# A change to a kernel

A Trainium2 kernel in raw Bass. Each change is traced through the code before it is run; then its result is given, and at the end why.

## The inputs

The reference program's inputs, by name, type and shape:

~~~text
r_x: float32 [1024, 2048]
ids: int32 [1024, 4]
tbl_0: float32 [1000000, 4]
tbl_1: float32 [10000, 4]
tbl_2: float32 [10000, 4]
tbl_3: float32 [100000, 4]
W_top1: float32 [2560, 512]
b_top1: float32 [512]
W_top2: float32 [512, 256]
b_top2: float32 [256]
W_top3: float32 [256, 1]
L0_rec_er_W1: float32 [2048, 2048]
L0_rec_er_b1: float32 [2048]
L0_rec_er_g1: float32 [2048]
L0_rec_er_be1: float32 [2048]
L0_rec_er_W2: float32 [2048, 2048]
L0_rec_er_b2: float32 [2048]
L0_rec_ei_W1: float32 [2048, 2048]
L0_rec_ei_b1: float32 [2048]
L0_rec_ei_g1: float32 [2048]
L0_rec_ei_be1: float32 [2048]
L0_rec_ei_W2: float32 [2048, 2048]
L0_rec_ei_b2: float32 [2048]
L0_rec_Wq_r: float32 [512, 512]
L0_rec_bq_r: float32 [512]
L0_rec_Wq_i: float32 [512, 512]
L0_rec_bq_i: float32 [512]
L0_rec_Wk_r: float32 [512, 512]
L0_rec_bk_r: float32 [512]
L0_rec_Wk_i: float32 [512, 512]
L0_rec_bk_i: float32 [512]
L0_rec_Wv_r: float32 [512, 512]
L0_rec_bv_r: float32 [512]
L0_rec_Wv_i: float32 [512, 512]
L0_rec_bv_i: float32 [512]
L0_rec_Wo_r: float32 [512, 512]
L0_rec_bo_r: float32 [512]
L0_rec_Wo_i: float32 [512, 512]
L0_rec_bo_i: float32 [512]
L0_rec_int_Wr: float32 [4, 512, 512]
L0_rec_int_Wi: float32 [4, 512, 512]
L0_rec_meas_Mr: float32 [512, 512]
L0_rec_meas_Mi: float32 [512, 512]
L0_rec_post_W: float32 [512, 512]
L0_rec_post_b: float32 [512]
L0_rec_post_g: float32 [512]
L0_rec_post_be: float32 [512]
~~~

## The kernel

This version passes the check below. Parts that the changes do not touch are left out, as marked.

~~~python
from contextlib import ExitStack
import concourse.bass as bass
import concourse.mybir as mybir
F32 = mybir.dt.float32
F32R = mybir.dt.float32r
BF16 = mybir.dt.bfloat16
U32 = mybir.dt.uint32
ACT = mybir.ActivationFunctionType
ALU = mybir.AluOpType
AX = mybir.AxisListType
P = 128
TOK = 1024
# ... lines 13 to 19 left out
TT = TOK // P
PARTITION = 224 * 1024 - 32
BT = 64
GB = P // N
SB = 8
KI = IN // P
KD = D // P
# ... lines 27 to 31 left out
TR = 8
COL_B2 = 4 * KI
COL_BC = 4 * KI + 2 * MT
COL_PG = COL_BC + 8 * KD
# ... lines 36 to 41 left out
def split3(mm, out, ahi, alo, bhi, blo, first, last, **more):
    mm(out, ahi, bhi, start=first, stop=False, **more)
    mm(out, ahi, blo, start=False, stop=False, **more)
    return mm(out, alo, bhi, start=False, stop=last, **more)
def zeroth(c):
    return isinstance(c, int) and c == 0
class Stage:
    def __init__(self, nc, tag):
        self.nc, self.tag, self.ctx, self.sems = nc, tag, ExitStack(), []
    def sb(self, name, shape, dt=F32):
        return self.ctx.enter_context(self.nc.sbuf_tensor(f"{self.tag}_{name}", shape, dt))
# ... lines 53 to 56 left out
    def sem(self, name):
        made = self.ctx.enter_context(self.nc.semaphore(f"{self.tag}_{name}"))
        self.sems.append(made)
        return made
# ... lines 61 to 63 left out
def phase_first_layers(nc, g):
    s = Stage(nc, "a")
    R, RW, HW = 3, 4, 256
    NM = 7
    X_OF = (((0, 0), (0, 1)), ((1, 0), (1, 1)), ((0, 0),), ((1, 1),), ((0, 1), (1, 1)), ((0, 0), (1, 1)), ((1, 0), (0, 0)))
# ... lines 69 to 92 left out
    with s.ctx:
        quads = (g.xraw, g.c11, g.c21, g.c22)
        x, wraw = g.x_all, g.w_ring
        hst = g.c21[:, :, :].rearrange("p a (b f) -> p (a b) f", b=2)
        hl = g.c11[:, :, :].rearrange("p (a b) (c f) -> p a (b c) f", a=2, c=4)
        hi = s.sb("hi", [P, R, 3 * W], F32R)
        lo = s.sb("lo", [P, R, 3 * W], F32R)
# ... lines 100 to 108 left out
        w_loaded = g.ring_in
# ... lines 110 to 207 left out
        def _(act):
# ... lines 209 to 216 left out
            def normalise(br, half, t):
                act.wait_ge(shift_done, 2 * br + half + 1)
                i = br * TT + half * TH + t
                for q in (2 * half, 2 * half + 1):
                    ins = act.activation(quads[q][:, t, :], quads[q][:, t, :], ACT.Identity, bias=shift[:, i:i + 1],
                                         scale=g.rstd[:, i:i + 1])
                ins.then_inc(normed, 1)
# ... lines 224 to 233 left out
            for st in range(STEPS):
# ... lines 235 to 241 left out
                else:
                    act.wait_ge(x_loaded[k], 32)
                    xs = x_block(k, *X_OF[m][0])
# ... lines 245 to 267 left out
            for j in range(2):
                src = g.h_scr[0, :, :, j * HW:j * HW + HW]
                act.dma_start(hl[:, j, :, :], src.rearrange("t p f -> p t f")).then_inc(g.h_loaded[j], 16)
        @block.vector
        def _(dve):
# ... lines 273 to 289 left out
            def low(st):
# ... lines 291 to 302 left out
                xs = sums[:, st % 2, 0:W] if len(X_OF[m]) == 2 else x_block(k, *X_OF[m][0])
# ... lines 304 to 325 left out
            def statistics(br, m, t):
                q = FINAL[m]
                dve.wait_ge(c_made, added(br * NM + m) + len(INTO[m]) * (t + 1))
                for c in range(2):
                    i = (quad_chunk(br, q) + c) * TT + quad_rows(q) + t
                    dve.bn_stats(g.stats[:, i:i + 1, :], quads[q][:, t, c * W:(c + 1) * W]).then_inc(stats_done, 1)
# ... lines 332 to 373 left out
        def _(pe):
            def pair(st, t):
                br, m, k = parts(st)
                p, r = br * NM + m, st % R
                if k == 0 and p > 0:
                    pe.wait_ge(c_made, added(p - 1) + len(INTO[(p - 1) % NM]) * (t + 1))
                rows = slice(t * P, (t + 1) * P)
                for c in range(2):
                    f = slice((1 + c) * W, (2 + c) * W)
                    ins = split3(pe.matmul, g.ps[:, 2 * t + c, :], hi[:, r, rows], lo[:, r, rows], hi[:, r, f], lo[:, r, f],
                                 k == 0 and FRESH[m], k == KH - 1, skip_group_check=not FRESH[m])
                if k == KH - 1:
                    ins.then_inc(bank_full, 1)
                elif t == TH - 1:
                    ins.then_inc(used, 1)
# ... lines 389 to 413 left out
def phase_second_layers(nc, g):
    s = Stage(nc, "b")
    R, RW, HW = 3, 4, 256
# ... lines 417 to 446 left out
    with s.ctx:
        quads = (g.xraw, g.c11, g.c21, g.c22)
        gr, wraw = g.x_all, g.w_ring
        hl = g.c11[:, :, :].rearrange("p (a b) (c f) -> p a (b c) f", a=2, c=4)
        hi = s.sb("hi", [P, R, 3 * W], F32R)
        lo = s.sb("lo", [P, R, 3 * W], F32R)
# ... lines 453 to 455 left out
        w_loaded, base = g.ring_in, g.ring_base
# ... lines 457 to 464 left out
        turned = s.sem("turned")
        gelu_done = s.sem("gelu_done")
        s_hi = s.sem("s_hi")
        s_split = s.sem("s_split")
# ... lines 469 to 491 left out
        def _(sp):
# ... lines 493 to 506 left out
            for st in range(ALL):
# ... lines 508 to 511 left out
                for i, (a, b) in enumerate(W_OF[m]):
# ... lines 513 to 516 left out
                    src = second_piece(g, br, k + KH * b, 4 * a + (0 if p is None else 2 * p), cs)
# ... lines 518 to 523 left out
            for e in range(2):
                for h in range(2):
                    src = g.s_scr[e, h].rearrange("c p k n b -> p c (k n b)")[:, 0:BT // GB, :]
                    sp.dma_start(sx[:, e, h, :, :, :].bitcast(F32).rearrange("p g k c -> p g (k c)"), src).then_inc(g.x_loaded[e], 16)
        @block.gpsimd
        def _(pool):
            def store(br, m):
                q = FINAL[m]
                done = br * 4 * len(FINAL) + 4 * list(FINAL).index(m)
                a, j = q // 2, q % 2
                for i in range(4):
                    for h, ready, src, sent in ((0, s_hi, shi[:, i % 2, :], st_hi[i % 2]), (1, s_split, quarter(q, i), st_lo[q])):
                        pool.wait_ge(ready, done + i + 1)
                        c = CT * j + 4 * i
                        dst = g.s_scr[br, h, c:c + 4, :, 2 * a:2 * a + 2].rearrange("c p k n b -> p c (k n b)")
                        pool.dma_start(dst, (src.bitcast(F32) if h == 0 else src).rearrange("p (c x) -> p c x", c=4)).then_inc(sent, 16)
# ... lines 540 to 546 left out
        def _(act):
# ... lines 548 to 558 left out
            def load_h(br, j):
                src = g.h_scr[br * 4 + j // 2, :, :, (j % 2) * HW:(j % 2) * HW + HW]
                act.dma_start(hl[:, j % 2, :, :], src.rearrange("t p f -> p t f")).then_inc(h_loaded[j % 2], 16)
            def gelu(br, kt):
# ... lines 563 to 567 left out
                act.activation(gr[:, place(kt), :], g.ps[:, bank:bank + 2, :].rearrange("p a n -> p (a n)"), ACT.Gelu,
                               bias=g.cols[:, (2 * br + 1) * KI + kt:(2 * br + 1) * KI + kt + 1],
                               scale=g.cols[:, 2 * br * KI + kt:2 * br * KI + kt + 1]).then_inc(gelu_done, 1)
# ... lines 571 to 742 left out
        def _(pe):
# ... lines 744 to 771 left out
            def pair(st, t):
                br, m, p, k = parts(st)
                for f in (2 * t, 2 * t + 1):
                    if k == 0:
                        if m == 1 and f >= TH:
                            pe.wait_ge(c_made, begun(br, 1) - TH + (f - TH + 1))
                        elif m == 1:
                            pe.wait_ge(gelu_done, (br + 1) * KI)
                        elif m == 2:
                            pe.wait_ge(c_made, begun(br, 1) + f + 1)
                        else:
                            pe.wait_ge(c_made, begun(br, m - 1) + len(INTO[m - 1]) * (t + 1))
                    ins = product(st % R, f, f, k == 0, k == KH - 1, FRESH[m])
                    if k == KH - 1 and m == 1:
                        ins.then_inc(bank_full, 1)
                if k == KH - 1 and m > 1:
                    ins.then_inc(bank_full, 1)
                elif k < KH - 1 and t == TH - 1:
                    ins.then_inc(used, 1)
            for st in range(ALL):
# ... lines 792 to 805 left out
                elif not (m == 2 and k == KH - 1):
                    pe.wait_ge(split, st + 1)
                    for t in range(TH):
                        pair(st, t)
def phase_states(nc, g):
    s = Stage(nc, "s")
    NB = TOK // BT
    C = N * BT
    NG = BT // GB
    GH = NG * 2
    SG = GB // SB
    SC = N * SB
    NP = 8 * KD
    M_Q, M_K, M_V, M_O = 0, 2, 4, 6
    LAST_B = NB - 1
    LAST = TT - 1
    LEAST = 1e-34
    FLOOR = 2e-38
# ... lines 824 to 829 stand in the diff
        wraw = g.wraw
        turns = ExitStack()
        def sb_t(name, shape, dt=F32):
            return turns.enter_context(nc.sbuf_tensor(f"t_{name}", shape, dt))
# ... lines 834 to 866 left out
        sqr = s.sb("sqr", [P, 2, W])
# ... lines 868 to 874 left out
        def f32(ap):
            return ap.bitcast(F32)
# ... lines 877 to 882 stand in the diff
        zhi, zlo = whi[:, 25, :], wlo[:, 25, :]
        rhi, rlo = whi[:, 26, :], wlo[:, 26, :]
        z = sqi[:, 0, :]
        yt, yj = sqi[:, 1, 0:TOP2], sqi[:, 1, TOP2:]
        def turned(t, x):
            w = 18 + 3 * (t % 2) + x
            return whi[:, w, :], wlo[:, w, :]
# ... lines 890 to 917 left out
        w_loaded, w_hi, w_split = g.w_loaded, g.w_hi, g.w_split
# ... lines 919 to 923 left out
        multiplied = s.sem("multiplied")
# ... lines 925 to 928 left out
        newton = s.sem("newton")
        unit = s.sem("unit")
        chain = s.sem("chain")
# ... lines 932 to 937 stand in the diff
        folded = s.sem("folded")
        len_done = s.sem("len_done")
        len_inv = s.sem("len_inv")
        scaled = s.sem("scaled")
        stored = s.sem("stored")
        row_in = s.sem("row_in")
# ... lines 944 to 952 stand in the diff
        a_turned = s.sem("a_turned")
        a_hi = s.sem("a_hi")
# ... lines 955 to 985 left out
        M_RESTS = 2 * KD
        def rests(n):
            return n - min(max(n - 2 * NP, 0), M_RESTS)
        def last_home(i):
            return (ohi, olo)[i // 2][:, :, :, :].rearrange("p k e c -> p (k e c)")[:, (i % 2) * 2 * W:(i % 2 + 1) * 2 * W]
        def bcol(mat, m, rows=slice(0, P)):
# ... lines 992 to 1000 left out
                body(b, False)
        def last(b):
# ... lines 1003 to 1009 stand in the diff
            return tt[:, 0, :]
        @block.sync
# ... lines 1012 to 1018 stand in the diff
            def load_s(b, e):
                for h in range(2):
                    src = g.s_scr[e, h].rearrange("c p k n b -> p c (k n b)")[:, bass.ds(b * NG, NG), :]
                    sp.dma_start(sx[:, e, h, :, :, :].bitcast(F32).rearrange("p g k c -> p g (k c)"),
                                 src).then_inc(x_loaded[e], 16)
            def store_a(b):
                for m in range(KD):
                    sp.wait_ge(t_split, b * 8 + (2 * m + 2))
                    for e in range(2):
                        for h, t in enumerate((thi, tlo)):
# ... lines 1029 to 1050 left out
            def load(t, n):
                if not zeroth(t) or n >= 2:
                    sp.wait_ge(multiplied, t * 8 + (2 * n - 2))
                for half in range(P // BT):
                    src = g.a_scr[bass.ds(t * (P // BT) + half, 1), n].rearrange("o p v k t -> p (o v k) t")
                    sp.dma_start(ax[:, n % 2, :, :, half * BT:(half + 1) * BT].bitcast(F32).rearrange(
                        "p v k t -> p (v k) t"), src).then_inc(a_loaded[n % 2], 16)
            def store(t):
                sp.wait_ge(scaled, t + 1)
                sp.dma_start(g.sup_scr[bass.ds(t, 1)].rearrange("o p a n -> p (o a n)"),
                             sup[:, :, :].rearrange("p a n -> p (a n)")).then_inc(stored, 16)
# ... lines 1062 to 1099 left out
            load(LAST, 3)
            store(LAST - 2)
            sp.wait_ge(multiplied, LAST * 8 + 6)
# ... lines 1103 to 1108 left out
            sp.wait_ge(multiplied, LAST * 8 + 8)
# ... lines 1110 to 1112 left out
                piece(i)
            store(LAST - 1)
            sup_back(3)
# ... lines 1116 to 1124 stand in the diff
            done = g.out.rearrange("(t p) o -> p (t o)", p=P)
            sp.wait_ge(y_done, LAST)
            sp.dma_start(done[:, 0:LAST], y[:, 0:LAST], allow_slow_non_contiguous=True).then_inc(out_done, 16)
            sp.wait_ge(y_done, TT)
            sp.dma_start(done[:, LAST:TT], y[:, LAST:TT], allow_slow_non_contiguous=True).then_inc(out_done, 16)
            sp.wait_ge(out_done, 32)
        @block.gpsimd
        def _(pool):
            def fold(t):
                pool.wait_ge(folded, t * 2 + 1)
                if not isinstance(t, int) or t < LAST:
                    pool.wait_ge(newton, t * 2 + 3)
                pool.wait_ge(stored, t * 16)
                pool.tensor_tensor(sup[:, :, :], cs[:, :, 2, :], cs[:, :, 3, :], ALU.add).then_inc(folded, 1)
            for i in range(4):
                for h, ready, src, sent in ((0, last_hi, f32(last_home(i)), g.st_hi[i % 2]), (1, last_split, g.c22[:, i, :], g.st_lo[3])):
# ... lines 1141 to 1143 left out
                    pool.dma_start(dst, src.rearrange("p (c x) -> p c x", c=4)).then_inc(sent, 16)
# ... lines 1145 to 1147 left out
            for t in range(TT):
                pool.wait_ge(projected, (t + 2) * 8 + 5)
                for f, tbl in enumerate((g.tbl_0, g.tbl_1, g.tbl_2, g.tbl_3)):
                    pool.indirect_dma_start(
                        out=emb[:, t, f * N:(f + 1) * N], out_offset=None, in_=tbl,
                        in_offset=bass.IndirectOffsetOnAxis(ap=ids[:, t, f:f + 1].bitcast(U32), axis=0)).then_inc(emb_in, 16)
# ... lines 1154 to 1162 stand in the diff
            def q_evac(b, m):
                if not isinstance(b, int) or 4 * b + m >= 2:
                    act.wait_ge(scored, b * 4 + (m - 1))
# ... lines 1166 to 1171 left out
            def t_square(b, m):
# ... lines 1173 to 1175 left out
                act.activation(sq[:, :, :, :].rearrange("p a g c -> p (a g c)"), b_sc[:, m % 2, 0:2 * GH * SC],
                               ACT.Square).then_inc(t_squared, 1)
# ... lines 1178 to 1210 left out
            def pieces(i0, i1):
                for i in range(i0, i1):
                    act.wait_ge(w_loaded[i % TR], 16 * (i // TR + 1))
                    act.activation(whi[:, i % NP, :], wraw[:, i % NP, :], ACT.Copy).then_inc(w_hi, 1)
# ... lines 1215 to 1248 left out
            def negate(t, n):
# ... lines 1250 to 1252 left out
                for h in range(2):
                    act.activation(ng[:, n % 2, h, :, :], f32(ax[:, n % 2, 2 + h, :, :]), ACT.Copy,
                                   scale=-1.0).then_inc(negated, 1)
# ... lines 1256 to 1286 left out
            def length(t):
                act.wait_ge(folded, t * 2 + 2)
                if isinstance(t, int) and t == LAST:
                    junk = cs[:, 0, 0:2, :]
                else:
                    junk = sqi[:, :, :]
                    act.wait_ge(mag_done, t * 4 + 8)
                    act.wait_ge(newton, t * 2 + 4)
                act.activation(junk, sup[:, :, :], ACT.Square, accum_out=nrm[:, 0:1]).then_inc(len_done, 1)
                act.wait_ge(len_done, t * 2 + 1)
                act.activation(nrm[:, 1:2], nrm[:, 0:1], ACT.Sqrt, bias=g.tiny[:, :]).then_inc(len_done, 1)
            def scale(t):
                act.wait_ge(len_inv, t + 1)
                act.activation(sup[:, :, :], sup[:, :, :], ACT.Copy, scale=nrm[:, 2:3]).then_inc(scaled, 1)
            def body(t, first):
# ... lines 1302 to 1312 left out
                if not first:
                    length(t - 1)
                begin(t, 0, 2)
                if not first:
# ... lines 1317 to 1334 stand in the diff
            def amp_high(t):
                act.wait_ge(a_turned, t + 1)
                if t >= 1:
                    act.wait_ge(posted, t)
                act.activation(ahi, g.ps[:, B_POST, :], ACT.Copy).then_inc(a_hi, 1)
# ... lines 1340 to 1342 left out
            def gelu(t):
# ... lines 1344 to 1346 left out
                else:
                    act.wait_ge(newton, 2 * TT)
                for k in range(KD):
                    act.activation(z[:, k * P:(k + 1) * P], g.ps[:, B_TOP1, k * P:(k + 1) * P], ACT.Gelu,
                                   bias=g.cols[:, COL_PBE + k:COL_PBE + k + 1],
                                   scale=g.cols[:, COL_PG + k:COL_PG + k + 1]).then_inc(z_done, 1)
# ... lines 1353 to 1355 left out
                act.activation(zhi, z, ACT.Copy).then_inc(z_hi, 1)
# ... lines 1357 to 1371 left out
            pieces(NP + 4, NP + 2 * KD)
# ... lines 1373 to 1375 left out
            pieces(NP + 2 * KD, NP + 3 * KD)
            t_high(LAST_B, 2)
            t_high(LAST_B, 3)
            pieces(NP + 3 * KD, NP + 4 * KD)
            negate(0, 1)
            pieces(NP + 4 * KD, 2 * NP)
            act.wait_ge(k_made, 2)
            negate(0, 2)
            body(0, True)
            with act.Fori(1, LAST) as t:
# ... lines 1386 to 1417 stand in the diff
                if 0 <= e - 2 < TT:
                    gelu(e - 2)
                if 0 <= e - 3 < TT:
                    relu(e - 3)
# ... lines 1422 to 1433 stand in the diff
                if not isinstance(b, int) or 4 * b + m >= 2:
                    dve.wait_ge(scored, b * 4 + (m - 1))
                dve.wait_ge(projected, b * 8 + (2 * m + 2))
                for h in range(2):
                    for e, part, at_half, sign in K_PARTS:
                        ins = dve.tensor_scalar(ks[half(at_half), m % 2, h, part, :], b_k[half(h), m % 2, e * C:(e + 1) * C],
                                                bcol(M_K + e, m, half(h)), float(sign), ALU.add, ALU.mult)
                    ins.then_inc(k_read[h], 1)
            def pick(b, m):
# ... lines 1443 to 1445 left out
                dve.tensor_tensor(m2[:, :, :], sq[:, 0, :, :], sq[:, 1, :, :], ALU.add).then_inc(t_summed, 1)
                terms = m2[:, :, :].rearrange("p g (n b) -> p (g n) b", n=N)
                dve.wait_ge(t_summed, b * 4 + (m + 1))
                dve.tensor_tensor(terms, terms, same[:, :].unsqueeze(1).to_broadcast([P, GH * N, SB]), ALU.mult).then_inc(stepped, 1)
# ... lines 1450 to 1452 left out
                dve.tensor_reduce(mg2[:, m, :, :].rearrange("p g n -> p (g n)"), terms, AX.X, ALU.add).then_inc(picked, 1)
# ... lines 1454 to 1510 left out
            def pieces(i0, i1):
                for i in range(i0, i1):
                    assert not 2 * NP <= i < 2 * NP + M_RESTS
                    dve.wait_ge(w_hi, i + 1)
                    dve.tensor_tensor(wlo[:, i % NP, :], wraw[:, i % NP, :], f32(whi[:, i % NP, :]),
                                      ALU.subtract).then_inc(w_split, 1)
# ... lines 1517 to 1554 left out
            def inverse_length(b):
                dve.wait_ge(len_done, b * 2 + 2)
                dve.reciprocal(nrm[:, 2:3], nrm[:, 1:2]).then_inc(len_inv, 1)
            class Tile:
# ... lines 1559 to 1564 left out
                def add_squares(self, h):
                    dve.wait_ge(squared, self.t * 8 + (4 * h + 4))
                    dve.tensor_tensor(sqi[:, :, :], sqr[:, :, :], sqi[:, :, :], ALU.add).then_inc(summed, 1)
                def refine(self, h):
                    n = slice(2 * h, 2 * h + 2)
                    dve.wait_ge(seeded, self.t * 2 + (h + 1))
                    dve.wait_ge(mag_done, self.t * 4 + (2 * h + 1))
                    if h == 0 and not self.first:
                        dve.wait_ge(weighed, self.t)
                    self.link(dve.scalar_tensor_tensor(out=inv[:, n, :], in0=mag[:, n, :], scalar=-1.0, in1=sqr[:, :, :],
                                                       op0=ALU.mult, op1=ALU.mult))
                    dve.scalar_tensor_tensor(out=inv[:, n, :], in0=inv[:, n, :], scalar=2.0, in1=sqr[:, :, :],
                                             op0=ALU.add, op1=ALU.mult).then_inc(newton, 1)
                    dve.wait_ge(newton, self.t * 2 + (h + 1))
                def unit_vector(self, n):
                    if not self.first and n in (0, 2):
                        dve.wait_ge(folded, self.t * 2 - (1 - n // 2))
                    dve.tensor_tensor(cs[:, :, n, :], g.ps[:, 2 * n:2 * n + 2, :],
                                      inv[:, n, :].unsqueeze(1).to_broadcast([P, 2, W]), ALU.mult).then_inc(unit, 1)
                def pair(self, i, j):
                    t, p = self.t, p_of(i, j)
                    if i == 0 and j < 3:
                        dve.wait_ge(mag_done, t * 4 + 2 * j)
                    self.link(dve.tensor_tensor(zz[:, :], zero[:, i, :], zero[:, j, :], ALU.add))
                    dve.wait_ge(unit, done_units(t, j))
                    if (i, j) != (0, 1):
                        dve.wait_ge(w_begun, t * N + (j if i == 0 else 4))
                    elif not self.first:
                        dve.wait_ge(w_begun, t * N)
                    self.link(dve.tensor_tensor(tt[:, :, :], cs[:, :, i, :], cs[:, :, j, :], ALU.mult))
                    self.link(dve.tensor_tensor(p, p, tt[:, 1, :], ALU.add))
                    ins = dve.tensor_tensor(p, p, zz[:, :], ALU.add)
                    if i == 0:
                        ins.then_inc(p_made, 1)
                        dve.wait_ge(p_made, t * 3 + j)
                    else:
                        self.link(ins)
# ... lines 1602 to 1609 left out
                def units(self):
                    self.refine(0)
                    self.unit_vector(0)
                    self.unit_vector(1)
                    self.add_squares(1)
# ... lines 1615 to 1632 left out
                def pairs_23(self):
                    self.pair(2, 3)
                    self.weigh(2, 3, 3, 2)
                    self.weigh(2, 3, 2, 3)
                    self.rescale(2, 4)
                def product(self):
                    dve.wait_ge(rescaled, self.t * 3 + 3)
                    dve.tensor_tensor(cs[:, :, :, :], cs[:, :, :, :], inv[:, :, :].unsqueeze(1).to_broadcast([P, 2, N, W]),
                                      ALU.mult).then_inc(weighed, 1)
                    dve.wait_ge(weighed, self.t + 1)
                    dve.tensor_tensor(cs[:, :, 2:4, :], cs[:, :, 0:2, :], cs[:, :, 2:4, :], ALU.add).then_inc(folded, 1)
                    assert self.done == STEPS
            def body(t, first):
                tile = Tile(t, first)
                if first:
                    tile.add_squares(0)
                tile.units()
                tile.pair(0, 1)
                tile.refine(1)
                tile.unit_vector(2)
                tile.unit_vector(3)
                tile.pairs_02()
                if not first:
                    inverse_length(t - 1)
                tile.pairs_03()
                tile.pairs_12()
                tile.pairs_13()
# ... lines 1660 to 1684 stand in the diff
                dve.tensor_tensor(u, g.ps[:, B_POST, :], row[:, 0:W], ALU.add).then_inc(u_read, 1)
                dve.wait_ge(u_read, t + 1)
# ... lines 1687 to 1692 stand in the diff
                dve.tensor_scalar(u, u, umv[:, 0:1], usd[:, 1:2], ALU.subtract, ALU.mult).then_inc(u_ready, 1)
            def z_low(t):
                dve.wait_ge(z_hi, t + 1)
                dve.tensor_tensor(zlo, z, f32(zhi), ALU.subtract).then_inc(z_split, 1)
            def add_rx(t):
                dve.wait_ge(tx_in[t % 2], 16 * (t // 2 + 1))
                dve.wait_ge(top1, t + 1)
                dve.tensor_tensor(tx[t % 2], g.ps[:, B_TOP1, :], tx[t % 2], ALU.add).then_inc(t1_read, 1)
            def r_low(t):
                dve.wait_ge(r_hi, t + 1)
                dve.scalar_tensor_tensor(out=rlo, in0=g.ps[:, B_TOP2, :], scalar=0.0, in1=f32(rhi),
                                         op0=ALU.max, op1=ALU.subtract).then_inc(r_split, 1)
            def output(t):
                dve.wait_ge(top2, t + 1)
                dve.tensor_tensor(yt, g.ps[:, B_TOP2, 0:TOP2], row[:, W:W + TOP2], ALU.add).then_inc(y_step, 1)
                dve.wait_ge(y_step, t + 1)
                dve.scalar_tensor_tensor(out=yj, in0=yt, scalar=0.0, in1=row[:, W + TOP2:2 * W],
                                         op0=ALU.max, op1=ALU.mult, accum_out=y[:, t:t + 1]).then_inc(y_done, 1)
# ... lines 1711 to 1724 left out
            pieces(NP + 4, NP + 2 * KD)
            t_low(LAST_B, 0)
            t_low(LAST_B, 1)
            pieces(NP + 2 * KD, NP + 3 * KD)
            t_low(LAST_B, 2)
            t_low(LAST_B, 3)
            pieces(NP + 3 * KD, 2 * NP)
            for i in range(2):
                dve.wait_ge(a_stored[i], 64 * (2 * NB + 1))
            body(0, True)
            body(1, False)
# ... lines 1736 to 1758 stand in the diff
                if 0 <= e - 2 < TT:
# ... lines 1760 to 1770 stand in the diff
                    normalise(e - 1)
                if 0 <= e - 2 < TT:
# ... lines 1773 to 1782 stand in the diff
                pe.wait_ge(w_split, (M_Q, M_K)[i] * KD + 2 * KD)
                if i == 0:
                    if not isinstance(b, int) or 4 * b + m >= 1:
                        pe.wait_ge(q_read, b * 8 + 2 * m)
                elif not isinstance(b, int) or 4 * b + m >= 2:
# ... lines 1788 to 1792 left out
                for e in range(2):
                    pe.wait_ge(x_loaded[e], b * 32 + 32)
                    for k in range(KD):
                        w = ((M_Q, M_K)[i] + e) * KD + k
                        mm = split3(pe.matmul, out[:, e * C:(e + 1) * C], whi[:, w, m * P:(m + 1) * P],
                                    wlo[:, w, m * P:(m + 1) * P], sx[:, e, 0, :, k, :], sx[:, e, 1, :, k, :],
                                    k == 0, k == KD - 1)
                mm.then_inc(projected, 1)
            def values(b, i):
# ... lines 1802 to 1812 left out
                for k in range(KD):
                    w = (M_V + e) * KD + k
                    mm = split3(pe.matmul, b_val[i], sx[:, e, 0, gr, k, :], sx[:, e, 1, gr, k, :],
                                whi[:, w, :], wlo[:, w, :], k == 0, k == KD - 1)
                mm.then_inc(v_full, 1)
            def score(b, m):
# ... lines 1819 to 1826 left out
                for h in range(2):
                    for gr in range(NG):
# ... lines 1829 to 1831 left out
                        for sg in range(SG):
                            mm = pe.matmul(bank[sg * SC:(sg + 1) * SC, :, h * NG + gr], q[:, sg], k[:, sg], start=True, stop=True)
                mm.then_inc(scored, 1)
            def mix(b, m):
# ... lines 1836 to 1839 left out
                for h in range(2):
                    for gr in range(NG):
                        x = h * NG + gr
                        mm = pe.matmul(pm(b, m)[:, x * P:(x + 1) * P],
# ... lines 1844 to 1846 left out
            def out_part(b, m, e, k0, k1):
                for k in range(k0, k1):
                    w = (M_O + e) * KD + k
                    mm = split3(pe.matmul, o_bank(b, m)[:, e * C:(e + 1) * C], whi[:, w, m * P:(m + 1) * P],
# ... lines 1851 to 1853 left out
            def project_out(b, m):
# ... lines 1855 to 1863 left out
                for e in range(2):
                    mm = out_part(b, m, e, 0, KD)
# ... lines 1866 to 1905 left out
            def vectors(t, n, first):
# ... lines 1907 to 1910 left out
                for part in range(2):
                    for x in range(2):
                        if part == 0 and x == 1:
                            pe.wait_ge(negated, t * 8 + (2 * n + 2))
                        for k in range(KD):
                            w = (2 * n + (x if part == 0 else 1 - x)) * KD + k
                            if part == 0 and first:
                                pe.wait_ge(w_split, NP + w + 1)
                            a = ax[:, n % 2, :, k, :]
                            hi, lo = ((a[:, 0], a[:, 1]), (ng[:, n % 2, 0, k, :], ng[:, n % 2, 1, k, :]) if part == 0
                                      else (a[:, 2], a[:, 3]))[x]
                            mm = split3(pe.matmul, g.ps[:, 2 * n + part, :], hi, lo, whi[:, w, :], wlo[:, w, :],
                                        x == 0 and k == 0, x == 1 and k == KD - 1)
                    mm.then_inc(multiplied, 1)
            def turn_sup(t):
                pe.wait_ge(sup_in[t % 2], 16 * (t // 2 + 1))
                if t == 0:
                    pe.wait_ge(unit, done_units(LAST, 0))
                else:
                    pe.wait_ge(s_split, t * 3)
                for part in range(2):
# ... lines 1932 to 1950 stand in the diff
                    mm = pe.transpose(g.ps[:, bank, k * P:(k + 1) * P], src[:, k * P:(k + 1) * P], g.ident[:, :])
                mm.then_inc(done, 1)
            def layer(bank, hi, lo, piece, done, width=W):
                for k in range(KD):
                    c = slice(k * P, (k + 1) * P)
                    if width == W:
                        wh, wl = whi[:, piece + k, :], wlo[:, piece + k, :]
                    else:
                        half = slice((k % 2) * width, (k % 2 + 1) * width)
                        wh, wl = whi[:, piece + k // 2, half], wlo[:, piece + k // 2, half]
                    mm = split3(pe.matmul, g.ps[:, bank, 0:width], hi[:, c], lo[:, c], wh, wl, k == 0, k == KD - 1)
                mm.then_inc(done, 1)
            def turn_amp(t):
                pe.wait_ge(amp_done, t + 1)
                if t == 0:
                    pe.wait_ge(unit, done_units(LAST, 2))
                else:
                    pe.wait_ge(u_read, t)
                turn(amp, B_POST, a_turned)
            def post(t):
                pe.wait_ge(w_split, rests(2 * NP + W_T1))
                pe.wait_ge(a_split, t + 1)
                layer(B_POST, ahi, alo, W_POST, posted)
# ... lines 1974 to 1980 stand in the diff
            def top_one(t):
                pe.wait_ge(w_split, rests(2 * NP + W_T2))
                pe.wait_ge(z_split, t + 1)
                layer(B_TOP1, zhi, zlo, W_T1, top1)
            def turn_r(t):
                pe.wait_ge(t1_read, t + 1)
                if t == 0:
                    pe.wait_ge(unit, done_units(LAST, 3))
                else:
                    pe.wait_ge(y_step, t)
                turn(tx[t % 2], B_TOP2, r_turned)
            def top_two(t):
                pe.wait_ge(w_split, rests(2 * NP + N_TOP))
                pe.wait_ge(r_split, t + 1)
                layer(B_TOP2, rhi, rlo, W_T2, top2, TOP2)
            pe.sem_inc(unit, N)
# ... lines 1997 to 2000 left out
                    vectors(t, n, False)
            turn_sup(0)
# ... lines 2003 to 2008 stand in the diff
                    turn_amp(e - 1)
                if 0 <= e - 2 < TT:
                    turn_z(e - 2)
# ... lines 2012 to 2018 stand in the diff
                    top_one(e - 2)
                if 0 <= e - 3 < TT:
                    top_two(e - 3)
def build(nc, g):
    with ExitStack() as ctx:
        g.ps = ctx.enter_context(nc.psum_tensor("banks", [P, 8, W], F32))
        g.cols = ctx.enter_context(nc.sbuf_tensor("cols", [P, NCOL], F32))
        g.ident = ctx.enter_context(nc.sbuf_tensor("ident", [P, P], F32))
# ... lines 2027 to 2037 left out
        with ExitStack() as first:
            g.x_all = first.enter_context(nc.sbuf_tensor("x_all", [P, KI, TOK], F32))
# ... lines 2040 to 2042 left out
            g.w_ring = first.enter_context(nc.sbuf_tensor("w_ring", [P, 4, 2 * W], F32))
        g.hi = s.sb("hi", [P, 2 * KI, W], F32R)
        with nc.sbuf_tensor("g_wraw", [P, 2 * KI, W], F32) as g.wraw:
            pass
        g.lo = s.sb("lo", [P, 2 * KI, W], F32R)
        g.w_loaded = [s.sem(f"w_loaded{i}") for i in range(TR)]
        g.x_loaded = [s.sem(f"x_loaded{e}") for e in range(2)]
        g.w_hi = s.sem("w_hi")
# ... lines 2051 to 2058 left out
        with nc.sbuf_tensor("stats", [P, CHUNKS_A * TT, 6], F32) as g.stats, ExitStack() as ctx2:
            g.mv = ctx2.enter_context(nc.sbuf_tensor("mv", [P, 2 * TT, 2], F32))
            g.rstd = ctx2.enter_context(nc.sbuf_tensor("rstd", [P, 2 * TT], F32))
# ... lines 2062 to 2072 left out
def layout(inputs):
# ... lines 2074 to 2092 left out
    pieces = []
# ... lines 2094 to 2108 left out
def program(nc, arrays):
# ... lines 2110 to 2118 left out
    g.h_scr = nc.dram_tensor("h_scr", (CHUNKS_A, TT, P, W), F32, kind="Internal").ap()
    g.s_scr = nc.dram_tensor("s_scr", (2, 2, TOK // GB, P, KD, N, GB), F32, kind="Internal").ap()
    g.a_scr = nc.dram_tensor("a_scr", (TOK // BT, N, P, 4, KD, BT), F32, kind="Internal").ap()
# ... lines 2122 to 2132 left out
~~~

## The check

Each version is built for the chip and then run in the instruction-level simulator with its race detector on. The run must end, and the outputs must be finite and agree with the reference within bounds. A version can fail by a data race, a semaphore race, a deadlock, NaN or inf, wrong values, a read of memory that it has not written, or a refusal by the build. The simulator fills memory that was never written with NaN and refuses most reads of bytes that still belong to an earlier tile. The race detector takes semaphore waits and drains, with what follows from them, as order. Queue order serves between TensorE's matmuls and transposes, except in the row-tile case below; on another engine it does not order a compute instruction's write after an earlier compute instruction's read, whatever the distance. It also counts as data races, when nothing orders them, two engines on one PSUM bank and 32-partition quadrant, reads included; two matmuls from different row tiles of one tiling mode into one bank and quadrant; and two Pool instructions in which different Q7 cores both read or both write the same 16 partitions, the cores being counted from each operand's start partition. A wait on an engine's compute instruction covers its earlier compute instructions. Most reads of SBUF or PSUM bytes last written under another tensor's name are refused, padding included.

## Change 1, to the kernel above

~~~diff
--- before.py
+++ after.py
@@ -824,6 +824,7 @@
     WEIGHED = {(0, 1): 0, (0, 2): 1, (0, 3): 1, (1, 2): 2, (1, 3): 2, (2, 3): 2}
     STEPS = 2 + 6 + 2 * 6 + 3 + sum(WEIGHED.values())
     W_MR, W_MI, W_POST, W_T1, W_T2 = 0, KD, 2 * KD, 3 * KD, 4 * KD
+    W_MS = 27
     with s.ctx:
         ids, emb, k01 = g.ids_sb, g.emb, g.k01
         whi, wlo = g.hi, g.lo
@@ -877,6 +878,7 @@
         tx = [ef[:, b, :] for b in range(2)]
         row = ef[:, 2:4, :].rearrange("p a n -> p (a n)")
         sqm = ef[:, 4:6, :]
+        s_sum, m_sum = sqr[:, 0, :], sqr[:, 1, :]
         amp, u = ef[:, 6, :], ef[:, 7, :]
         e_sup = [ef[:, 8 + 2 * b:10 + 2 * b, :].rearrange("p a (k x) -> p a k x", k=KD) for b in range(2)]
         ahi, alo = whi[:, 24, :], wlo[:, 24, :]
@@ -932,6 +934,8 @@
         st_in = s.sem("st_in")
         p_made = s.sem("p_made")
         w_begun = s.sem("w_begun")
+        ms_made = s.sem("ms_made")
+        ms_hi = s.sem("ms_hi")
         m_split = s.sem("m_split")
         rescaled = s.sem("rescaled")
         weighed = s.sem("weighed")
@@ -944,9 +948,13 @@
         sup_in = [s.sem(f"sup_in{i}") for i in range(2)]
         tx_in = [s.sem(f"tx_in{i}") for i in range(2)]
         s_turned = s.sem("s_turned")
+        s_copied = s.sem("s_copied")
+        m_copied = s.sem("m_copied")
+        s_summed = s.sem("s_summed")
         s_hi = s.sem("s_hi")
         s_split = s.sem("s_split")
         measured = s.sem("measured")
+        m_step = s.sem("m_step")
         m_squared = s.sem("m_squared")
         m_summed = s.sem("m_summed")
         amp_done = s.sem("amp_done")
@@ -1003,7 +1011,7 @@
             return isinstance(b, int) and b == LAST_B
         def pm(b, m):
             return (b_pm, b_q, b_k[:, 0, :], b_k[:, 1, :])[m] if last(b) else b_pm
-        B_SUP, B_M, B_POST, B_TOP1, B_TOP2 = 0, 2, 4, 5, 6
+        B_SUP, B_M, B_POST, B_TOP1, B_TOP2 = 0, 2, 5, 6, 7
         def done_units(t, n):
             return t * N + (N + n + 1)
         def p_of(i, j):
@@ -1012,7 +1020,7 @@
         def _(sp):
             def piece(i):
                 if 2 * NP <= i - TR < 2 * NP + M_RESTS:
-                    sp.wait_ge(m_split, i - TR - 2 * NP + 1)
+                    sp.wait_ge(w_hi, i - TR + 1)
                 elif i >= TR:
                     sp.wait_ge(w_split, rests(i - TR + 1))
                 sp.dma_start(wraw[:, i % NP, :], g.w_pieces[i]).then_inc(w_loaded[i % TR], 16)
@@ -1116,9 +1124,9 @@
             sup_back(4)
             sup_back(5)
             top_x(2)
-            store(LAST)
             sup_back(6)
             top_x(3)
+            store(LAST)
             sup_back(7)
             for t in range(4, TT):
                 top_x(t)
@@ -1154,9 +1162,6 @@
             fold(0)
             with pool.Fori(1, LAST) as t:
                 fold(t)
-            for i in range(2 * NP, 2 * NP + M_RESTS):
-                pool.wait_ge(w_hi, i + 1)
-                pool.tensor_tensor(wlo[:, i % NP, :], wraw[:, i % NP, :], f32(whi[:, i % NP, :]), ALU.subtract).then_inc(m_split, 1)
             fold(LAST)
         @block.scalar
         def _(act):
@@ -1317,18 +1322,36 @@
                     scale(t - 1)
                 begin(t, 0, 3)
                 negate(t + 1, 2)
-            def sup_high(t):
-                for x, sign in ((0, 1), (1, 1), (1, -1)):
-                    act.wait_ge(s_turned, t * 2 + x + 1)
+            def sup_copy(t):
+                act.wait_ge(s_turned, t * 2 + 2)
+                if t >= 1:
+                    act.wait_ge(s_split, t * 3)
+                else:
+                    act.wait_ge(newton, 2 * TT)
+                act.activation(s_sum, g.ps[:, B_SUP + 1, :], ACT.Copy).then_inc(s_copied, 1)
+            def m_copy(t):
+                act.wait_ge(measured, t * 3 + 1)
+                if t >= 1:
+                    act.wait_ge(m_step, t * 3)
+                else:
+                    act.wait_ge(newton, 2 * TT)
+                act.activation(m_sum, g.ps[:, B_M, :], ACT.Copy).then_inc(m_copied, 1)
+            def sup_high(t, xs=range(3)):
+                for x in xs:
+                    if x < 2:
+                        act.wait_ge(s_turned, t * 2 + x + 1)
+                    else:
+                        act.wait_ge(s_summed, t + 1)
                     if t >= 2:
-                        act.wait_ge(measured, 2 * (t - 1))
-                    hi = turned(t, x if sign > 0 else 2)[0]
-                    act.activation(hi, g.ps[:, B_SUP + x, :], ACT.Copy, scale=float(sign)).then_inc(s_hi, 1)
-            def square_m(t, part):
-                act.wait_ge(measured, 2 * t + part + 1)
-                if t >= 1:
-                    act.wait_ge(m_summed, t)
-                act.activation(sqm[:, part, :], g.ps[:, B_M + part, :], ACT.Square).then_inc(m_squared, 1)
+                        act.wait_ge(measured, 3 * (t - 1))
+                    src = g.ps[:, B_SUP + x, :] if x < 2 else s_sum
+                    act.activation(turned(t, x)[0], src, ACT.Copy).then_inc(s_hi, 1)
+            def sum_high():
+                act.wait_ge(ms_made, 1)
+                act.activation(whi[:, W_MS:W_MS + KD, :], wraw[:, W_MS:W_MS + KD, :], ACT.Copy).then_inc(ms_hi, 1)
+            def square_m(t):
+                act.wait_ge(m_step, 3 * t + 3)
+                act.activation(sqm, sqm, ACT.Square).then_inc(m_squared, 1)
             def amplitude(t):
                 act.wait_ge(m_summed, t + 1)
                 act.activation(amp, amp, ACT.Sqrt).then_inc(amp_done, 1)
@@ -1386,32 +1409,35 @@
                 body(t, False)
             t = LAST
             squares(t, 0)
+            pieces(2 * NP, 2 * NP + 2 * KD)
             negate(t, 3)
             squares(t, 1)
             lengths(t, 0)
-            pieces(2 * NP, 2 * NP + KD)
             squares(t, 2)
-            pieces(2 * NP + KD, 2 * NP + 2 * KD)
+            sum_high()
             squares(t, 3)
-            sup_high(0)
+            sup_high(0, (0, 1))
             lengths(t, 1)
             strengths(t)
+            sup_copy(0)
+            m_copy(0)
+            sup_high(0, (2,))
+            sup_copy(1)
+            sup_high(1, (0, 1))
             begin(t, 0, 1)
+            sup_high(1, (2,))
             length(t - 1)
-            square_m(0, 0)
+            square_m(0)
+            amplitude(0)
+            pieces(2 * NP + 2 * KD, 2 * NP + 3 * KD)
             begin(t, 0, 2)
             scale(t - 1)
-            sup_high(1)
             begin(t, 0, 3)
-            pieces(2 * NP + 2 * KD, 2 * NP + 3 * KD)
-            square_m(0, 1)
-            amplitude(0)
             for e in range(1, TT + 3):
-                if e == 4:
-                    length(LAST)
                 if e < TT:
-                    square_m(e, 0)
+                    m_copy(e)
                 if e + 1 < TT:
+                    sup_copy(e + 1)
                     sup_high(e + 1)
                 if e - 1 < TT:
                     amp_high(e - 1)
@@ -1422,12 +1448,15 @@
                 if e == 1:
                     pieces(2 * NP + 3 * KD, 2 * NP + N_TOP)
                 if e == 4:
-                    scale(LAST)
+                    length(LAST)
                 if e < TT:
-                    square_m(e, 1)
-                    amplitude(e)
+                    square_m(e)
                 if e - 1 < TT:
                     deviation(e - 1)
+                if e < TT:
+                    amplitude(e)
+                if e == 4:
+                    scale(LAST)
         @block.vector
         def _(dve):
             def k_evac(b, m):
@@ -1660,25 +1689,45 @@
                 tile.pairs_23()
                 Tile(t + 1, False).add_squares(0)
                 tile.product()
-            def sup_low(t):
-                for x, sign in ((0, 1), (1, 1), (1, -1)):
-                    hi, lo = turned(t, x if sign > 0 else 2)
-                    dve.wait_ge(s_hi, t * 3 + (1 if x == 0 else 3))
-                    if sign > 0:
-                        ins = dve.tensor_tensor(lo, g.ps[:, B_SUP + x, :], f32(hi), ALU.subtract)
-                    else:
-                        ins = dve.scalar_tensor_tensor(out=lo, in0=g.ps[:, B_SUP + x, :], scalar=-1.0, in1=f32(hi),
-                                                       op0=ALU.mult, op1=ALU.subtract)
-                    ins.then_inc(s_split, 1)
+            def weights_summed():
+                for i in range(2 * NP, 2 * NP + 2 * KD):
+                    dve.wait_ge(w_loaded[i % TR], 16 * (i // TR + 1))
+                dve.wait_ge(multiplied, LAST * 8 + 8)
+                dve.tensor_tensor(wraw[:, W_MS:W_MS + KD, :], wraw[:, W_MR:W_MR + KD, :], wraw[:, W_MI:W_MI + KD, :],
+                                  ALU.add).then_inc(ms_made, 1)
+            def m_rests(w):
+                if w == W_MS:
+                    dve.wait_ge(ms_hi, 1)
+                else:
+                    dve.wait_ge(w_hi, 2 * NP + w + KD)
+                    dve.wait_ge(ms_made, 1)
+                dve.tensor_tensor(wlo[:, w:w + KD, :], wraw[:, w:w + KD, :], f32(whi[:, w:w + KD, :]),
+                                  ALU.subtract).then_inc(m_split, 1)
+            def sup_sum(t):
+                dve.wait_ge(s_copied, t + 1)
+                dve.tensor_tensor(s_sum, g.ps[:, B_SUP, :], s_sum, ALU.add).then_inc(s_summed, 1)
+            def sup_low(t, xs=range(3)):
+                for x in xs:
+                    hi, lo = turned(t, x)
+                    dve.wait_ge(s_hi, t * 3 + x + 1)
+                    dve.tensor_tensor(lo, g.ps[:, B_SUP + x, :] if x < 2 else s_sum, f32(hi), ALU.subtract).then_inc(s_split, 1)
+            def m_parts(t):
+                dve.wait_ge(m_copied, t + 1)
+                dve.wait_ge(measured, t * 3 + 2)
+                dve.tensor_tensor(sqm[:, 0, :], m_sum, g.ps[:, B_M + 1, :], ALU.subtract).then_inc(m_step, 1)
+                dve.tensor_tensor(m_sum, m_sum, g.ps[:, B_M + 1, :], ALU.add).then_inc(m_step, 1)
+                dve.wait_ge(m_step, t * 3 + 2)
+                dve.wait_ge(measured, t * 3 + 3)
+                dve.tensor_tensor(sqm[:, 1, :], g.ps[:, B_M + 2, :], m_sum, ALU.subtract).then_inc(m_step, 1)
             def sum_m(t):
-                dve.wait_ge(m_squared, t * 2 + 2)
+                dve.wait_ge(m_squared, t + 1)
                 if t >= 1:
                     dve.wait_ge(a_turned, t)
                 dve.tensor_tensor(amp, sqm[:, 0, :], sqm[:, 1, :], ALU.add).then_inc(m_summed, 1)
             def amp_low(t):
                 dve.wait_ge(a_hi, t + 1)
                 dve.tensor_tensor(alo, g.ps[:, B_POST, :], f32(ahi), ALU.subtract).then_inc(a_split, 1)
-            def normalise(t):
+            def statistics(t):
                 dve.wait_ge(posted, t + 1)
                 if t >= 1:
                     dve.wait_ge(z_turned, t)
@@ -1687,6 +1736,7 @@
                 dve.bn_stats(ust[:, :], u).then_inc(u_step, 1)
                 dve.wait_ge(u_step, t * 3 + 1)
                 dve.bn_aggr(umv[:, :], ust[:, :]).then_inc(u_step, 1)
+            def normalise(t):
                 dve.wait_ge(sd_done, t + 1)
                 dve.reciprocal(usd[:, 1:2], usd[:, 0:1]).then_inc(u_step, 1)
                 dve.wait_ge(u_step, t * 3 + 3)
@@ -1736,23 +1786,34 @@
             with dve.Fori(2, LAST) as t:
                 body(t, False)
             tile = Tile(LAST, False)
-            tile.units()
-            sup_low(0)
-            tile.pair(0, 1)
+            tile.refine(0)
+            tile.unit_vector(0)
+            tile.unit_vector(1)
+            weights_summed()
+            m_rests(W_MR)
+            tile.add_squares(1)
+            sup_low(0, (0, 1))
+            m_rests(W_MI)
             tile.refine(1)
             tile.unit_vector(2)
+            sup_sum(0)
+            m_rests(W_MS)
+            sup_low(0, (2,))
             tile.unit_vector(3)
+            tile.pair(0, 1)
+            sup_sum(1)
+            sup_low(1, (0, 1))
+            m_parts(0)
+            sup_low(1, (2,))
             tile.pairs_02()
             inverse_length(LAST - 1)
-            sup_low(1)
+            sum_m(0)
             tile.pairs_03()
             pieces(2 * NP + 2 * KD, 2 * NP + 3 * KD)
-            sum_m(0)
             dve.wait_ge(row_in, 16)
             for e in range(1, TT + 3):
-                if e == 4:
-                    inverse_length(LAST)
                 if e + 1 < TT:
+                    sup_sum(e + 1)
                     sup_low(e + 1)
                 if e - 1 < TT:
                     amp_low(e - 1)
@@ -1760,11 +1821,13 @@
                     z_low(e - 2)
                 if 0 <= e - 3 < TT:
                     r_low(e - 3)
+                if e < TT:
+                    m_parts(e)
                 if e == 1:
                     pieces(2 * NP + 3 * KD, 2 * NP + N_TOP)
                     tile.pairs_12()
-                if e == 2:
-                    tile.pairs_23()
+                if e - 1 < TT:
+                    statistics(e - 1)
                 if e < TT:
                     sum_m(e)
                 if e - 1 < TT:
@@ -1773,10 +1836,13 @@
                     add_rx(e - 2)
                 if 0 <= e - 3 < TT:
                     output(e - 3)
-                if e == 1:
+                if e == 2:
                     tile.pairs_13()
-                if e == 2:
+                if e == 3:
+                    tile.pairs_23()
                     tile.product()
+                if e == 4:
+                    inverse_length(LAST)
         @block.tensor
         def _(pe):
             def project(b, m, i):
@@ -1932,19 +1998,21 @@
                     for k in range(KD):
                         mm = pe.transpose(g.ps[:, B_SUP + part, k * P:(k + 1) * P], e_sup[t % 2][:, part, k, :], g.ident[:, :])
                     mm.then_inc(s_turned, 1)
-            def measure(t, part):
-                pe.wait_ge(m_split, M_RESTS)
-                pe.wait_ge(s_split, t * 3 + 3)
+            def measure(t, x):
+                pe.wait_ge(m_split, x + 1)
+                pe.wait_ge(s_split, t * 3 + x + 1)
                 if t == 0:
-                    pe.wait_ge(unit, done_units(LAST, 1))
+                    pe.wait_ge(unit, done_units(LAST, 1 + x // 2))
+                elif x == 0:
+                    pe.wait_ge(m_copied, t)
                 else:
-                    pe.wait_ge(m_squared, 2 * t - 1 + part)
-                for i, (x, w) in enumerate(((0, W_MR), (2, W_MI)) if part == 0 else ((0, W_MI), (1, W_MR))):
-                    hi, lo = turned(t, x)
-                    for k in range(KD):
-                        c = slice(k * P, (k + 1) * P)
-                        mm = split3(pe.matmul, g.ps[:, B_M + part, :], hi[:, c], lo[:, c], whi[:, w + k, :], wlo[:, w + k, :],
-                                    i == 0 and k == 0, i == 1 and k == KD - 1)
+                    pe.wait_ge(m_step, 3 * t - 2 + x)
+                hi, lo = turned(t, x)
+                w = (W_MR, W_MI, W_MS)[x]
+                for k in range(KD):
+                    c = slice(k * P, (k + 1) * P)
+                    mm = split3(pe.matmul, g.ps[:, B_M + x, :], hi[:, c], lo[:, c], whi[:, w + k, :], wlo[:, w + k, :],
+                                k == 0, k == KD - 1)
                 mm.then_inc(measured, 1)
             def turn(src, bank, done):
                 for k in range(KD):
@@ -1974,7 +2042,7 @@
             def turn_z(t):
                 pe.wait_ge(u_ready, t + 1)
                 if t == 0:
-                    pe.wait_ge(unit, done_units(LAST, 2))
+                    pe.wait_ge(unit, done_units(LAST, 3))
                 else:
                     pe.wait_ge(t1_read, t)
                 turn(u, B_TOP1, z_turned)
@@ -2003,6 +2071,7 @@
             for e in range(TT + 3):
                 if e < TT:
                     measure(e, 0)
+                    measure(e, 1)
                 if e + 1 < TT:
                     turn_sup(e + 1)
                 if 0 <= e - 1 < TT:
@@ -2012,7 +2081,7 @@
                 if 0 <= e - 3 < TT:
                     turn_r(e - 3)
                 if e < TT:
-                    measure(e, 1)
+                    measure(e, 2)
                 if 0 <= e - 1 < TT:
                     post(e - 1)
                 if 0 <= e - 2 < TT:
~~~

### Trace

**Step 1. The hunks in order.**
- Constants: `W_MS = 27` names weight slots 27 to 30.
- SBUF: `s_sum`, `m_sum` alias `sqr[:, 0, :]` and `sqr[:, 1, :]`.
- Semaphores added: `ms_made`, `ms_hi`, `s_copied`, `m_copied`, `s_summed`, `m_step`.
- Banks: `B_POST, B_TOP1, B_TOP2` move from 4, 5, 6 to 5, 6, 7, so `B_M` may use 2, 3, 4.
- Sync: `piece` waits on `w_hi` in place of `m_split`; `store(LAST)` moves behind `top_x(3)`.
- Pool: the `wlo` subtractions for pieces 64 to 71 go.
- Scalar: `sup_copy`, `m_copy`, `sum_high` are new; `sup_high` and `square_m` are rewritten; the tail is reordered.
- Vector: `weights_summed`, `m_rests`, `sup_sum`, `m_parts` are new; `sup_low` is rewritten; `statistics` is split from `normalise`; the tile's parts are reordered.
- Tensor: `measure(t, x)` has three products; `turn_z(0)` waits for unit 3.

**Step 2. Arithmetic.** The products are Sr·MR, Si·MI and (Sr+Si)(MR+MI). `m_parts` forms m0 − m1, then m2 − (m0 + m1), which is Sr·MI + Si·MR. The old form used the same two quantities. The values are right.

**Step 3. Slots.** The PSUM tensor `[P, 8, W]` in fp32 gives W = 512, and the piece layout gives KD = 4 and NP = 32. `W_MS` covers 27 to 30. `turned` uses 18 to 23, and `ahi`, `zhi`, `rhi` use 24 to 26. No overlap. `g_wraw` is released before `lo` is allocated, so `wraw` and `wlo` probably share bytes. `m_rests` is then an in-place subtraction, and the order matters. It waits `w_hi >= 2 * NP + w + KD` and `ms_made`, so both readers of raw slots 0 to 7 have finished. For `W_MS` it waits `ms_hi`. `weights_summed` writes slots 27 to 30 only after `multiplied >= LAST * 8 + 8`, when the last vectors no longer need them. This holds.

**Step 4. Does the looser `piece` wait make a semaphore race?** Piece 72 increments `w_loaded[0]` after `w_hi >= 65`, and ACT reached 65 only after `w_loaded[0] >= 144`. The Vector wait for 144 can be met only by increments up to piece 64. No.

**Step 5. Start of the tail, for a deadlock.** ACT runs `pieces(64, 72)` before `negate(t, 3)`, and Sync issues pieces somewhere behind `multiplied >= LAST * 8 + 6`. Which pieces come before the wait for `+ 8` is in left-out lines; that stays open. After that, DVE `weights_summed` gives `ms_made`, ACT `sum_high` gives `ms_hi`, and `squares(t, 3)` feeds `add_squares(1)`. Besides `sup_in`, `turn_sup(0)` needs unit 0 only. `sup_high(0, (0, 1))` gives `s_hi` 2, and `sup_low(0, (0, 1))` gives `s_split` 2. `sup_copy(0)` waits `newton` 16, which `refine(1)` supplies. No cycle shows in printed lines.

**Step 6. Bank owners in `measure`.** At t = 0, x = 0 and 1 write banks 2 and 3 after unit 1, and x = 2 writes bank 4 after unit 2. `turn_amp(0)` uses bank 5 after unit 2; banks 6 and 7 wait for unit 3. For t >= 1, bank 2 waits `m_copied >= t`. Bank 3 waits `m_step >= 3t - 1`, the second reader of bank 3. Bank 4 waits `3t`. All are closed.

**Step 7. Banks 0 and 1: do ACT and DVE ever read one at once?** Readers of bank 0 are `sup_high` x = 0, `sup_sum`, and `sup_low` x = 0.
- t = 0: ACT runs `sup_high(0, (0, 1))` and then `sup_copy(0)`. DVE `sup_sum(0)` waits `s_copied >= 1`, which covers the earlier ACT read of bank 0. Ordered.
- t = 1: ACT runs `sup_copy(1)`, incrementing `s_copied` to 2, and then `sup_high(1, (0, 1))`. Its x = 0 trip waits only `s_turned >= 3` and reads `g.ps[:, B_SUP, :]`, bank 0. The `measured` wait is skipped for t < 2. DVE `sup_sum(1)` waits `s_copied >= 2` and reads `g.ps[:, B_SUP, :]`, also bank 0. Neither waits for the other: `s_summed` is waited only at x = 2, and `s_hi` 4 is waited only by `sup_low`, after `sup_sum`.
- Middle, t = 4 (e = 3): `sup_copy(4)` and then all of `sup_high(4)`. The wait `measured >= 9` concerns tile 2 and says nothing of `sup_sum(4)`. The same pair is unordered.
- Last, t = 7: the same again.

The Trainium skill's PSUM page says that a ScalarE read against a VectorE read on one bank and quadrant collides and can return wrong data. The check counts reads as well. The pair spans all 128 partitions, so it is a data race on every build.

**Step 8. `m_parts` within DVE.** The first `tensor_tensor` reads `m_sum`; the second, directly behind it, writes `m_sum` in place. The first `dve.wait_ge(m_step, t * 3 + 2)` stands after both. By the check's rule, queue order on DVE does not order a write after an earlier read, so this pair, at t = 0 already, is unordered as well. The later wait protects only the third operation.

**Step 9. The remaining `sqr` reuse.** `sup_copy(0)` and `m_copy(0)` write `sqr` behind `newton >= 16`, after `refine(1)` reads it. `sup_copy(t)` waits `s_split >= 3t`, and `m_copy(t)` waits `m_step >= 3t`, so both copies are refilled after their last reader. `strengths` is left out and cannot be checked for `sqr`.

**Step 10. The rest of the tail.** `square_m(t)` waits `m_step` 3t + 3 and works on `sqm` in place. `m_parts(t+1)` rewrites `sqm` after DVE's own `sum_m(t)` read it. At e = 1, the chain amplitude(0), `turn_amp(0)`, `amp_low(0)` orders that read, because `a_hi` follows `a_turned`, which follows `m_summed`. `length(LAST)` at e = 4 follows `product` at e = 3 and the pool `fold(LAST)`; `inverse_length(LAST)` and `scale(LAST)` follow. No cycle is visible, and operands are fp32 with at most one PSUM input each.

**Step 11. Weighing.** The first faults met are unordered accesses. In DVE order, `sup_sum(1)` against `sup_high(1)` on bank 0 comes first, with `m_parts(0)` overwriting `m_sum` shortly behind it. Both are unordered on every schedule, since no wait joins them. Values would probably be right in the simulator. A hidden deadlock in the piece loads is possible, but no printed line supports it. The forecast is a data race.

Verdict before the run: it fails with a data race (chance of passing: 4 in 100).

### Result

The version failed with a data race.

~~~text
PsumBankConflict: PSUM bank conflict (core 0): DVE READ(banks) and the earlier Activation READ(banks) both use PSUM bank 0, partitions 0-31, and nothing orders them: the earlier instruction is Activation instruction #1675 and engine DVE is only synchronized with Activation instructions through #1674.
Prior Instruction I-13512 : ACT Activation wait:S[s_s_turned]>=3 out=[dt.float32r@g_hi_set+10752:[[16384, 128], [1, 512]]] in=[dt.float32@banks_set:[[4096, 128], [1, 512]], 0, 1, 0] func=ActivationFunctionType.Copy  update:S[s_s_hi]++1
Current Instruction I-15248 : DVE TensorTensor wait:S[s_s_copied]>=2 out=[dt.float32@s_sqr_set:[[1024, 128], [1, 512]]] in=[dt.float32@banks_set:[[4096, 128], [1, 512]], dt.float32@s_sqr_set:[[1024, 128], [1, 512]]] op=AluOpType.add  update:S[s_s_summed]++1
~~~

## Trying a fix

Step 7 found this: the Activation read waits `s_s_turned` >= 3 (`sup_high(1)`, x = 0), the DVE read waits `s_s_copied` >= 2 (`sup_sum(1)`), both on bank 0. `sup_sum` must also wait for that trip's `s_hi`. Step 8's unordered overwrite of `m_sum` gets a wait too.

~~~diff
--- before.py
+++ after.py
@@ -1706,4 +1706,5 @@
             def sup_sum(t):
                 dve.wait_ge(s_copied, t + 1)
+                dve.wait_ge(s_hi, t * 3 + 1)
                 dve.tensor_tensor(s_sum, g.ps[:, B_SUP, :], s_sum, ALU.add).then_inc(s_summed, 1)
             def sup_low(t, xs=range(3)):
@@ -1716,4 +1717,5 @@
                 dve.wait_ge(measured, t * 3 + 2)
                 dve.tensor_tensor(sqm[:, 0, :], m_sum, g.ps[:, B_M + 1, :], ALU.subtract).then_inc(m_step, 1)
+                dve.wait_ge(m_step, t * 3 + 1)
                 dve.tensor_tensor(m_sum, m_sum, g.ps[:, B_M + 1, :], ALU.add).then_inc(m_step, 1)
                 dve.wait_ge(m_step, t * 3 + 2)
~~~

Count 3t + 1 of `s_hi` is the x = 0 read of tile t, so bank 0 has one reader at a time. That trip needs nothing from `sup_sum(t)`, and `sup_low` waits for the same count, so no cycle arises. Count 3t + 1 of `m_step` is the first operation of `m_parts`. No count changes. The remaining risk is a hidden fault in left-out users of `sqr`, or later in the reordered tail; passing is likelier than not. Chance of passing: 72 in 100.

The patched version passed the check.

The run confirms that the two waits together make the version pass; it was not run on a chip. The `s_hi` wait cures the race and gives up only `sup_sum` overlapping the x = 0 trip. Issuing that trip before `sup_copy`, as tile 0 does, would also serve. No run reported the `m_sum` pair; the ground for the `m_step` wait is the check's rule that queue order on DVE does not order a write after an earlier read.

## Why change 1 failed

The deciding rule, in the check and the Trainium skill's PSUM page, is that two engines may not access one bank and quadrant at once, reads included. Before the change, DVE read the turned tile in bank 0 only in `sup_low`, behind the `s_hi` count of that trip.

On a chip. That page measured ScalarE and VectorE reads colliding with status 1004 and mostly wrong data. Harm follows whenever the two reads overlap, which is likely, since both follow the same copy.

The trace in hindsight. The forecast of a data race was right, and Step 7 decided it.

Step 8 is right that no wait stands between the read and the overwrite of `m_sum`, but no run shows that as a fault. The failing run stopped at `sup_sum(1)`, which DVE issues before `m_parts(0)`, and the patched version has a wait between the two operations.

Step 3's shared bytes were a guess. Step 5 left the order of the piece loads open, and Step 9 left `strengths` open. The patched version keeps those parts and passed, which settles both doubts for the check.

To carry over. When an access to a PSUM bank is added on a second engine, check that waits put it before or after each access by another engine to the same bank and 32-partition quadrant, reads included, for the later tiles as well as the first. A semaphore raised by a copy covers that copy and the compute instructions that precede it on its engine, and nothing behind it.
